# A change to a kernel

A Trainium2 kernel in raw Bass. Each change is traced through the code before it is run; then its result is given, and at the end why.

## The inputs

From the reference program:

~~~python
kernel_name = 'mk_vit_tower_postln_d1_tok_img1024_r4_ba3360'
~~~

The reference program's inputs, by name, type and shape:

~~~text
x: float32 [32, 3, 96, 96]
L0_tok_W: float32 [256, 768]
L0_tok_b: float32 [256]
L0_attn_bv_q: float32 [16, 16]
L0_attn_bv_k: float32 [16, 16]
L0_attn_bv_v: float32 [16, 16]
L0_ffn_gate_w: float32 [8, 256]
L0_ffn_gate_b: float32 [8]
L0_ffn_w1: float32 [8, 256, 352]
L0_ffn_b1: float32 [8, 352]
L0_ffn_w3: float32 [8, 256, 352]
L0_ffn_b3: float32 [8, 352]
L0_ffn_w2: float32 [8, 352, 256]
L0_ffn_b2: float32 [8, 256]
L0_ffn_sw1: float32 [256, 352]
L0_ffn_sb1: float32 [352]
L0_ffn_sw3: float32 [256, 352]
L0_ffn_sb3: float32 [352]
L0_ffn_sw2: float32 [352, 256]
L0_ffn_sb2: float32 [256]
~~~

## The kernel

This version passes the check below. Parts that the changes do not touch are left out, as marked.

~~~python
from contextlib import ExitStack
import concourse.bass as bass
from concourse import mybir
F32 = mybir.dt.float32
BF16 = mybir.dt.bfloat16
F32R = mybir.dt.float32r
I32 = mybir.dt.int32
ALU = mybir.AluOpType
ACT = mybir.ActivationFunctionType
AX = mybir.AxisListType
P = 128
EPS = 1e-5
MASKED = -1e30
def vit_layer(nc, patches_T, tok_wT, tok_b, bq, bk, bv_row, gate_wT, gate_b,
              w1, b1, w3, b3, w2, b2, sw1, sw3, sb13_T, sw2, sb2, out):
    K_IN, TOK = patches_T.shape
    D = tok_wT.shape[1]
    IMG = 36
    KC = K_IN // P
    C = D // P
    NH, HD = 16, 16
    HPC = P // HD
    GROUPS = P // 32
    BH = 4
    E, _, HID = w1.shape
    SH = E
    NE = E + 1
    TT = 3 * IMG
    NA = -(-TOK // TT)
    LAST = TOK - (NA - 1) * TT
    CH = 8 * IMG
    CHUNKS = [(s, min(CH, TOK - s)) for s in range(0, TOK, CH)]
    SLICES = [(0, 1), (1, KC // 2), (KC // 2, KC)]
    HALVES = [(0, KC // 2), (KC // 2, KC)]
    NT = TOK // P
    TOP = 2
    DT = 3
    R = (TOP * TOK - E) // P + E
    BATCHES = [(0, DT), (DT, NT - 3), (NT - 3, NT)]
    H2 = 2 * HID
    GRP = 3
    GT = GRP * P
    HC = [(s, min(P, HID - s)) for s in range(0, HID, P)]
    NHC = len(HC)
    h1_dram = nc.dram_tensor("h1_rows", (TOK, D), F32).ap()
    y_dram = nc.dram_tensor("y_rows", (TOP * TOK + R * P, D), F32).ap()
    with ExitStack() as ctx:
        def sb(name, shape, dt=F32):
            return ctx.enter_context(nc.sbuf_tensor(name, shape, dt))
        def sem(name):
            return ctx.enter_context(nc.semaphore(name))
        with ExitStack() as early:
            def split(name, width):
                return early.enter_context(nc.sbuf_tensor(name, [P, KC, width], F32R))
            w_hi, w_lo = split("w_hi", D), split("w_lo", D)
            patch_hi = [split(f"patch_hi{i}", CH) for i in range(2)]
            patch_lo = [split(f"patch_lo{i}", CH) for i in range(2)]
        htok = sb("htok", [P, NA, D])
        h1T = sb("h1T", [P, C, TOK])
        zT = sb("zT", [P, 2, C * TT])
        lex = sb("lex", [P, NT, E])
        probs = sb("probs", [P, NT, E])
        biased = sb("biased", [P, NT, E])
        rank = sb("rank", [P, NT, E])
        hot = sb("hot", [P, TOP, NT, E])
        tmp = sb("tmp", [P, TOP, NT, E])
        place = sb("place", [P, NT, E])
        xT = sb("xT", [P, 2, C * P])
        work = sb("work", [P, 6 * HID])
        hidT = sb("hidT", [P, 2, NHC, P])
        yb = sb("yb", [P, 2, D])
        ident = sb("ident", [P, P])
        ident_bf = sb("ident_bf", [P, P], BF16)
        zeros_tt = sb("zeros_tt", [TT, TT])
        mask_f = sb("mask_f", [TT, TT])
        mask_bf = sb("mask_bf", [TT, TT], BF16)
        before = sb("before", [P, P], BF16)
# ... lines 78 to 105 left out
        hT = hT_acc[:, :].rearrange("p (c t) -> p c t", c=C)
        acc = hT_acc[:, :].rearrange("p (t d) -> p t d", t=NT)
        resid = htok
        gath = sb("gath", [P, KC * TOK])
        patch = gath[:, :].rearrange("p (k t) -> p k t", k=KC)
        xg = gath[:, 0:2 * D].rearrange("p (u d) -> p u d", u=2)
        hsT = gath[:, TOP * NT * D:TOP * NT * D + 2 * NHC * GT].rearrange("p (u m t) -> p u m t", u=2, m=NHC)
        yg = gath[:, 0:TOP * NT * D].rearrange("p (t k d) -> p t k d", t=NT, k=TOP)
        QN = C * HPC * TT
        AN = NH * TT
        VN = NH * 32
        BN = max(2 * (QN + AN + VN), E * H2 + NE * D)
# ... lines 118 to 135 left out
        def route_f(n):
            route_at[0] += n
            return gath[:, route_at[0] - n:route_at[0]]
# ... lines 139 to 145 left out
        rw = sb("rw", [P, TOP, NT])
# ... lines 147 to 170 left out
        eid = sb("eid", [P, R], I32)
        diag = wT[:, :, :].rearrange("p k d -> p (k d)")[:, 0:(NT - DT) * TOP * P].rearrange(
            "p (t k q) -> p t k q", t=NT - DT, k=TOP)
        up1 = work[:, 0:HID]
        up3 = work[:, HID:2 * HID]
# ... lines 176 to 179 left out
        ps_lo = ctx.enter_context(nc.psum_tensor("ps_lo", [P, 4, 512], F32))
        ps_hi = ctx.enter_context(nc.psum_tensor("ps_hi", [P, 4, 512], F32))
# ... lines 182 to 216 left out
        shifted_ready = sem("shifted_ready")
        exp_done = sem("exp_done")
        sel_ready = sem("sel_ready")
        prefix_done = sem("prefix_done")
        in_tile_ready = sem("in_tile_ready")
        ids_ready = sem("ids_ready")
        at_pos_ready = sem("at_pos_ready")
        rw_ready = sem("rw_ready")
        diag_ready = sem("diag_ready")
        index_done = sem("index_done")
        eid_ready = sem("eid_ready")
        spare_ready = sem("spare_ready")
        idx_ready = sem("idx_ready")
        dest_ready = sem("dest_ready")
        xg_loaded = [sem(f"xg_loaded{i}") for i in range(2)]
        xtr_done = sem("xtr_done")
        xT_ready = sem("xT_ready")
        mm1_done = sem("mm1_done")
        sup_done = sem("sup_done")
        sup1_ready = sem("sup1_ready")
        sgated_ready = sem("sgated_ready")
        shid_ready = sem("shid_ready")
        up1_ready = sem("up1_ready")
        up3_ready = sem("up3_ready")
        gated_ready = sem("gated_ready")
        hid_ready = sem("hid_ready")
        htr_done = sem("htr_done")
        hidT_ready = sem("hidT_ready")
        mm2_done = sem("mm2_done")
        y_ready = sem("y_ready")
        resid_ready = sem("resid_ready")
        y_stored = [sem(f"y_stored{i}") for i in range(2)]
        yg_loaded = [sem(f"yg_loaded{i}") for i in range(NT)]
        mix0_ready = sem("mix0_ready")
        mix_ready = sem("mix_ready")
        sum_done = sem("sum_done")
        stats2_ready = sem("stats2_ready")
        mv2_ready = sem("mv2_ready")
        vareps2_ready = sem("vareps2_ready")
        rstd2_ready = sem("rstd2_ready")
        nmr2_ready = sem("nmr2_ready")
        final_ready = [sem(f"final_ready{i}") for i in range(len(BATCHES))]
        out_stored = sem("out_stored")
        SF = 2 * GRP
        UNITS = NT // GRP * NHC
        UF = UNITS - 2
        def shared_place(t):
            return t if t < SF else t + R
        LOOP0 = 4
        LOOP1 = R - 1
        def split_count(n, i):
            return 2 * (i + 1) if n == 0 else 2 * len(SLICES) + 2 * (n - 1) + i + 1
        POOL_FROM = 2
        def bank_pair(i):
            return (i + 1) % 2 if i < UF else (i - UF + 1) % 2
        def y_bank(t):
            return ps_hi[:, 0 if t % 2 == 1 and t != SF - 1 else 3, 0:D]
        def routed_y_bank(r):
            return ps_hi[:, 0 if isinstance(r, int) and r == R - 1 else 3, 0:D]
        def sum_of(t):
            if t < DT:
                return acc[:, t, :]
            banks = [ps_hi[:, 2]] + [ps_lo[:, i] for i in (2, 3, 0, 1)] + [ps_hi[:, 1]]
            return banks[t - DT][:, 0:D]
        def small_inputs():
            return [(bias_d[:, :], tok_b), (qk[:, 0, :], bq), (qk[:, 1, :], bk),
                    (vrow[:, :], bv_row.partition_broadcast(P)),
                    (gwT[:, :, :], gate_wT.rearrange("(c p) e -> p c e", p=P)),
                    (gb[:, :], gate_b.partition_broadcast(P))]
        block = ctx.enter_context(nc.Block())
        @block.sync
        def _(sp):
            s, m = CHUNKS[0]
            for i, (a, b) in enumerate(SLICES):
                sp.dma_start(wT[:, a:b, :],
                             tok_wT[a * P:b * P, :].rearrange("(k p) d -> p k d", p=P)).then_inc(slice_loaded[i], 16)
                sp.dma_start(patch[:, a:b, s:s + m], patches_T[a * P:b * P, s:s + m].rearrange(
                    "(k p) t -> p k t", p=P)).then_inc(slice_loaded[i], 16)
            for n, (s, m) in list(enumerate(CHUNKS))[1:]:
                sp.dma_start(patch[:, :, s:s + m],
                             patches_T[:, s:s + m].rearrange("(k p) t -> p k t", p=P)).then_inc(patch_loaded[n], 16)
                if n == 1:
                    for dst, src in small_inputs():
                        sp.dma_start(dst, src).then_inc(small_loaded, 16)
            full_rows = (HID // P) * P
            sp.dma_start(sb13[:, :, :], sb13_T).then_inc(sbias_loaded, 16)
            for e, (a, c, d) in [(SH, (sw1, sw3, sw2))] + [(e, (w1[e], w3[e], w2[e])) for e in range(E)]:
                for i, w in enumerate((a, c)):
                    sp.dma_start(w13[:, :, e * H2 + i * HID:e * H2 + (i + 1) * HID],
                                 w.rearrange("(c p) n -> p c n", p=P)).then_inc(weights_loaded, 16)
                sp.dma_start(w2s[:, 0:HID // P, e * D:(e + 1) * D],
                             d[0:full_rows, :].rearrange("(c p) n -> p c n", p=P)).then_inc(weights_loaded, 16)
                sp.dma_start(w2s[0:HID - full_rows, NHC - 1, e * D:(e + 1) * D],
                             d[full_rows:HID, :]).then_inc(weights_loaded, 16)
            with sp.Fori(0, NA - 1) as t:
                sp.wait_ge(h1_ready, t + 1)
                sp.dma_start(h1_dram[bass.ds(t * TT, TT), :], htok[0:TT, bass.ds(t, 1), :]).then_inc(h1_stored, 16)
            sp.wait_ge(h1_ready, NA)
            sp.dma_start(h1_dram[(NA - 1) * TT:TOK, :], htok[0:LAST, NA - 1, :]).then_inc(h1_stored, 16)
# ... lines 316 to 327 left out
            for t in range(NT):
                sp.dma_start(yg[:, t, :, :], y_dram[TOP * t * P:TOP * (t + 1) * P, :].rearrange(
                    "(p k) d -> p k d", k=TOP)).then_inc(yg_loaded[t], 16)
            for i, (a, b) in enumerate(BATCHES):
                sp.wait_ge(final_ready[i], b - a)
                sp.dma_start(out[a * P:b * P, :].rearrange("(t p) d -> p t d", p=P),
                             acc[:, a:b, :]).then_inc(out_stored, 16)
            sp.wait_ge(out_stored, 16 * len(BATCHES))
        @block.gpsimd
        def _(pool):
            chain = [0]
            def link(ins):
                chain[0] += 1
                ins.then_inc(pool_chain, 1)
                pool.wait_ge(pool_chain, chain[0])
            nc.gpsimd.memset(half_neg[:, :], -0.5)
            nc.gpsimd.memset(eps[:, :], EPS)
# ... lines 345 to 368 left out
            def inverse_deviation(t, u, rows):
                pool.wait_ge(mv_ready, t + 1)
                nc.gpsimd.tensor_tensor(var_eps[0:rows, u, :], mv[0:rows, u, 1:2], eps[0:rows, :],
                                        ALU.add).then_inc(vareps_ready, 1)
                pool.wait_ge(vareps_ready, t + 1)
                nc.gpsimd.tensor_tensor(rstd[0:rows, u, :], var_eps[0:rows, u, :], half_neg[0:rows, :],
                                        ALU.pow).then_inc(rstd_ready, 1)
            nc.gpsimd.iota(idx[:, :], [[P, R]], base=TOP * TOK, channel_multiplier=1).then_inc(pool_chain, 1)
            pool.wait_ge(pool_chain, chain[0] + 1)
            nc.gpsimd.tensor_copy(spare[:, :], idx[:, :]).then_inc(spare_ready, 1)
            for i in range(2):
                nc.gpsimd.memset(vt[i][:, :], 0.0).then_inc(vt_cleared, 1)
            a, b = HALVES[1]
            for n, (s, m) in list(enumerate(CHUNKS))[POOL_FROM:]:
                pool.wait_ge(patch_loaded[n], 16)
                pool.wait_ge(hi_ready, split_count(n, 1))
                pool.wait_ge(embed_done, C * (n - 1))
                nc.gpsimd.tensor_tensor(patch_lo[n % 2][:, a:b, 0:m], patch[:, a:b, s:s + m],
                                        patch_hi[n % 2][:, a:b, 0:m], ALU.subtract).then_inc(pool_lo_ready, 1)
            with pool.Fori(0, NA - 2, 2) as t:
                inverse_deviation(t, 0, TT)
                inverse_deviation(t + 1, 1, TT)
            inverse_deviation(NA - 1, 0, LAST)
            pool.wait_ge(sb2_loaded, 16)
            pool.wait_ge(resid_loaded, 16)
            for g in range(NT // GRP):
                r = resid[:, g * GRP:(g + 1) * GRP, :]
                nc.gpsimd.tensor_tensor(r, r, b2b[:, SH * D:(SH + 1) * D].unsqueeze(1).broadcast_to([P, GRP, D]),
                                        ALU.add).then_inc(resid_ready, 1)
            def gather(r):
                if r >= 2:
                    pool.wait_ge(xg_loaded[r % 2], 16 * (r // 2))
                    pool.wait_ge(xtr_done, r - 1)
                nc.gpsimd.indirect_dma_start(
                    out=xg[:, r % 2, :], out_offset=None, in_=h1_dram,
                    in_offset=bass.IndirectOffsetOnAxis(ap=idx[:, r:r + 1], axis=0),
                ).then_inc(xg_loaded[r % 2], 16)
            def scatter(r):
                pool.wait_ge(y_ready, SF + r + 1)
                nc.gpsimd.indirect_dma_start(
                    out=y_dram, out_offset=bass.IndirectOffsetOnAxis(ap=dest[:, r:r + 1], axis=0),
                    in_=yb[:, r % 2, :], in_offset=None,
                ).then_inc(y_stored[r % 2], 16)
            nc.gpsimd.memset(ids[:, 0:NT, 2 * R:3 * R], 0.0)
            pool.wait_ge(in_tile_ready, 1)
            nc.gpsimd.tensor_tensor(ids[:, :, 0:R], in_tile,
                                    part_f[:, :].unsqueeze(1).broadcast_to([P, TOP * NT, R]), ALU.mult)
            for k in range(TOP):
                nc.gpsimd.tensor_tensor(ids[:, k * NT:(k + 1) * NT, R:2 * R], in_tile[:, k * NT:(k + 1) * NT, :],
                                        iota_f[:, 0:NT].unsqueeze(2).broadcast_to([P, NT, R]), ALU.mult)
            nc.gpsimd.tensor_copy(ids[:, NT:2 * NT, 2 * R:3 * R], in_tile[:, NT:2 * NT, :]).then_inc(ids_ready, 1)
            pool.wait_ge(h1_stored, 16 * NA)
            pool.wait_ge(idx_ready, 1)
            LAG = 5
            for r in range(R + LAG):
                if r < R:
                    gather(r)
                if r == LAG:
                    pool.wait_ge(dest_ready, 1)
                if r >= LAG:
                    scatter(r - LAG)
            for i, (a, b) in enumerate(BATCHES):
                pool.wait_ge(mv2_ready, b)
                nc.gpsimd.tensor_tensor(var_eps2[:, a:b], mv2[:, a:b, 1], eps[:, :].broadcast_to([P, b - a]),
                                        ALU.add).then_inc(vareps2_ready, 1)
                pool.wait_ge(vareps2_ready, i + 1)
                nc.gpsimd.tensor_tensor(rstd2[:, a:b], var_eps2[:, a:b], half_neg[:, :].broadcast_to([P, b - a]),
                                        ALU.pow).then_inc(rstd2_ready, 1)
                pool.wait_ge(rstd2_ready, i + 1)
                nc.gpsimd.tensor_tensor(nmr2[:, a:b], mv2[:, a:b, 0], rstd2[:, a:b],
                                        ALU.mult).then_inc(nmr2_ready, 1)
                pool.wait_ge(nmr2_ready, 2 * i + 1)
                nc.gpsimd.tensor_tensor(nmr2[:, a:b], nmr2[:, a:b], neg_one[:, :].broadcast_to([P, b - a]),
                                        ALU.mult).then_inc(nmr2_ready, 1)
        @block.scalar
        def _(act):
            def keep_hT(n):
                s, m = CHUNKS[n]
                for c in range(C):
                    act.wait_ge(embed_done, C * n + c + 1)
                    nc.scalar.activation(hT[:, c, s:s + m], ps_hi[:, (n % 2) * C + c, 0:m], ACT.Identity,
                                         bias=bias_d[:, c:c + 1]).then_inc(hT_ready, 1)
            def sigmoid(t, u, rows):
                if not isinstance(t, int) or t >= 2:
                    act.wait_ge(av_done, t - 1)
                banks = NH // BH // C
                for c in range(C):
                    act.wait_ge(scores_done, t * C + c + 1)
                    nc.scalar.activation(
                        att[u][0:rows, c * banks:(c + 1) * banks, 0:BH * rows],
                        ps_lo[0:rows, c * banks:(c + 1) * banks, 0:BH * rows],
                        ACT.Sigmoid).then_inc(sig_done, 1)
            def keep_h1T(t, rows):
                act.wait_ge(h1tr_done, t + 1)
                nc.scalar.activation(h1T[:, :, bass.ds(t * TT, rows)],
                                     ps_hi[:, 3, 0:C * rows].rearrange("p (c t) -> p c t", c=C),
                                     ACT.Copy).then_inc(h1T_ready, 1)
            for i, (a, b) in enumerate(SLICES):
# ... lines 467 to 494 left out
            def shared_up1(i):
                rows, u, m = HC[i % NHC][1], bank_pair(i), i % NHC
                act.wait_ge(sup_done, i + 1)
                if i >= 2:
                    act.wait_ge(sgated_ready, i - 1)
                if i == UF:
                    act.wait_ge(gated_ready, R)
                    act.wait_ge(hid_ready, R)
                nc.scalar.activation(sup1[0:rows, u, :], ps_lo[0:rows, 2 * u, 0:GT], ACT.Identity,
                                     bias=sb13[0:rows, 0, m:m + 1]).then_inc(sup1_ready, 1)
            def shared_silu(i):
                rows, u, g, m = HC[i % NHC][1], bank_pair(i), i // NHC, i % NHC
                act.wait_ge(sgated_ready, i + 1)
                if i == 2 * NHC:
                    act.wait_ge(mm2_done, GRP)
                nc.scalar.activation(hsT[0:rows, g % 2, m, :], sgated[0:rows, u, :],
                                     ACT.Silu).then_inc(shid_ready, 1)
# ... lines 512 to 523 left out
            def keep_xT(r, u):
                act.wait_ge(xtr_done, r + 1)
                if not isinstance(r, int) or r >= 2:
                    act.wait_ge(mm1_done, r - 1)
                nc.scalar.activation(xT[:, u, :], ps_hi[:, 0, 0:C * P], ACT.Copy).then_inc(xT_ready, 1)
            def silu(r, u):
                act.wait_ge(gated_ready, r + 1)
                if not isinstance(r, int) or r >= 2:
                    act.wait_ge(htr_done, r - 1)
                nc.scalar.activation(hid[:, u, :], gated[:, u, :], ACT.Silu).then_inc(hid_ready, 1)
            def keep_hidT(r, u):
                act.wait_ge(htr_done, r + 1)
                if not isinstance(r, int) or r >= 2:
                    act.wait_ge(mm2_done, SF + r - 1)
                nc.scalar.activation(hidT[:, u, 0:NHC - 1, :], ps_hi[:, 1, 0:(NHC - 1) * P], ACT.Copy)
                rows = HC[-1][1]
                nc.scalar.activation(hidT[0:rows, u, NHC - 1, :], ps_hi[0:rows, 1, (NHC - 1) * P:NHC * P],
                                     ACT.Copy).then_inc(hidT_ready, 1)
            def step(r, u):
                if not isinstance(r, int) or r + 1 < R:
                    keep_xT(r + 1, 1 - u)
                if not isinstance(r, int) or r >= 1:
                    keep_hidT(r - 1, 1 - u)
                silu(r, u)
            def diagonals(t):
                act.wait_ge(rw_ready, 1)
                for k in range(TOP):
                    nc.scalar.activation(diag[:, t - DT, k, :], ident[:, :], ACT.Copy,
                                         scale=rw[:, k, t:t + 1]).then_inc(diag_ready, 1)
            keep_xT(0, 0)
            for r in range(LOOP0):
# ... lines 555 to 574 left out
        def _(dve):
            chain = [0]
            def link(ins):
                chain[0] += 1
                ins.then_inc(dve_chain, 1)
                dve.wait_ge(dve_chain, chain[0])
            v = nc.vector
            def keep_rest(rest, x, hi, done):
                dve.wait_ge(hi_ready, done)
                v.tensor_tensor(rest, x, hi, ALU.subtract).then_inc(lo_ready, 1)
            def rest_of_chunk(n):
                s, m = CHUNKS[n]
                dve.wait_ge(patch_loaded[n], 16)
                for i, (a, b) in enumerate(HALVES if n < POOL_FROM else HALVES[:1]):
                    if n >= 2:
                        dve.wait_ge(half_done, n - 1)
                    keep_rest(patch_lo[n % 2][:, a:b, 0:m], patch[:, a:b, s:s + m], patch_hi[n % 2][:, a:b, 0:m],
                              split_count(n, i))
# ... lines 593 to 614 left out
            def queries(t, u, rows):
                for c in range(C):
                    if not isinstance(t, int) or t >= 2:
                        dve.wait_ge(scores_done, t * C - (C - c) - 1)
                    v.tensor_tensor(qx[u][:, c, :, 0:rows],
                                    hT[:, bass.ds(c, 1), bass.ds(t * TT, rows)].broadcast_to([P, HPC, rows]),
                                    sel_qk[:, c, :].unsqueeze(2).broadcast_to([P, HPC, rows]),
                                    ALU.mult).then_inc(q_ready, 1)
            def values(t, u, rows):
                if isinstance(t, int) and t == 0:
# ... lines 625 to 635 left out
            def residual(t, u, rows):
                dve.wait_ge(av_done, t + 1)
                if not isinstance(t, int) or t >= 2:
                    dve.wait_ge(ztr_done, t - 1)
                v.tensor_tensor(zT[:, u, 0:C * rows].rearrange("p (c t) -> p c t", c=C),
                                ps_hi[:, 0, 0:C * rows].rearrange("p (c t) -> p c t", c=C),
                                hT[:, :, bass.ds(t * TT, rows)], ALU.add).then_inc(zT_ready, 1)
            def moments(t, u, rows):
                dve.wait_ge(ztr_done, t + 1)
                v.bn_stats(stats[0:rows, u, :], ps_hi[0:rows, 1, 0:D]).then_inc(stats_ready, 1)
                dve.wait_ge(consts_ready, 1)
                dve.wait_ge(stats_ready, t + 1)
                v.bn_aggr(mv[0:rows, u, :], stats[0:rows, u, :]).then_inc(mv_ready, 1)
            def normalise(t, u, rows):
                dve.wait_ge(rstd_ready, t + 1)
                v.tensor_scalar(htok[0:rows, bass.ds(t, 1), :], ps_hi[0:rows, 1, 0:D],
                                mv[0:rows, u, 0:1], rstd[0:rows, u, :], ALU.subtract,
                                ALU.mult).then_inc(h1_ready, 1)
            def tile(t, u, rows, next_rows, after_rows=TT):
                if after_rows:
                    queries(t + 2, u, after_rows)
                if next_rows:
                    values(t + 1, 1 - u, next_rows)
                if not isinstance(t, int) or t >= 1:
                    moments(t - 1, 1 - u, TT)
                residual(t, u, rows)
                if not isinstance(t, int) or t >= 1:
                    normalise(t - 1, 1 - u, TT)
# ... lines 664 to 692 left out
            def compare():
                other = biased[:, :, :].unsqueeze(2).broadcast_to([P, NT, E, E])
                own = biased[:, :, :].unsqueeze(3).broadcast_to([P, NT, E, E])
                v.tensor_tensor(pair_a[:, :, :, :], other, own, ALU.is_gt)
                link(v.tensor_tensor(pair_b[:, :, :, :], other, own, ALU.is_equal))
            def select():
                link(v.tensor_tensor(pair_b[:, :, :, :], pair_b[:, :, :, :],
                                     tri_i[:, :, :].unsqueeze(1).broadcast_to([P, NT, E, E]), ALU.mult))
                link(v.tensor_tensor(pair_a[:, :, :, :], pair_a[:, :, :, :], pair_b[:, :, :, :], ALU.add))
                link(v.tensor_reduce(rank[:, :, :], pair_a[:, :, :, :], AX.X, ALU.add))
                v.tensor_scalar(sel[:, 0:NT, :], rank[:, :, :], float(TOP), None, ALU.is_lt).then_inc(sel_ready, 1)
                for k in range(TOP):
                    last = v.tensor_scalar(hot[:, k, :, :], rank[:, :, :], float(k), None, ALU.is_equal)
                link(last)
                link(v.tensor_tensor(tmp[:, :, :, :], hot[:, :, :, :],
                                     probs[:, :, :].unsqueeze(1).broadcast_to([P, TOP, NT, E]), ALU.mult))
                v.tensor_reduce(rw[:, :, :], tmp[:, :, :, :], AX.X, ALU.add).then_inc(rw_ready, 1)
            def gate(r, u):
                e = dve.value_load(eid[0:1, bass.ds(r, 1)], min_val=0, max_val=E - 1)
# ... lines 712 to 714 left out
                for i, (dst, done) in enumerate(((up1, up1_ready), (up3, up3_ready))):
                    v.tensor_tensor(dst, ps_lo[:, u * 2 + i, 0:HID], b13[:, bass.ds(e * H2 + i * HID, HID)],
                                    ALU.add).then_inc(done, 1)
                dve.wait_ge(up1_ready, r + 1)
                dve.wait_ge(up3_ready, r + 1)
                if isinstance(r, int) and r == 0:
                    dve.wait_ge(shid_ready, UF)
                if not isinstance(r, int) or r >= 2:
                    dve.wait_ge(hid_ready, r - 1)
                v.tensor_tensor(gated[:, u, :], up1, up3, ALU.mult).then_inc(gated_ready, 1)
            def keep_y(r, u):
                dve.wait_ge(mm2_done, SF + r + 1)
                e = dve.value_load(eid[0:1, bass.ds(r, 1)], min_val=0, max_val=E - 1)
                if not isinstance(r, int) or r >= 2:
                    dve.wait_ge(y_stored[u], r // 2 * 16 if isinstance(r, int) else (r - u) * 8)
                v.tensor_tensor(yb[:, u, :], routed_y_bank(r), b2b[:, bass.ds(e * D, D)],
                                ALU.add).then_inc(y_ready, 1)
            def shared_gate(i):
                rows, u, m = HC[i % NHC][1], bank_pair(i), i % NHC
                dve.wait_ge(sup1_ready, i + 1)
                if i >= 2:
                    dve.wait_ge(shid_ready, i - 1)
                if i == UF:
                    dve.wait_ge(hid_ready, R)
                    dve.wait_ge(htr_done, R)
                v.scalar_tensor_tensor(out=sgated[0:rows, u, :], in0=ps_lo[0:rows, 2 * u + 1, 0:GT],
                                       scalar=sb13[0:rows, 1, m:m + 1], in1=sup1[0:rows, u, :],
                                       op0=ALU.add, op1=ALU.mult).then_inc(sgated_ready, 1)
            def keep_shared(t):
                dve.wait_ge(mm2_done, shared_place(t) + 1)
                dve.wait_ge(resid_ready, t // GRP + 1)
                v.tensor_tensor(acc[:, t, :], y_bank(t), resid[:, t, :], ALU.add).then_inc(y_ready, 1)
            def step(r, u):
                gate(r, u)
                if not isinstance(r, int) or r >= 2:
                    keep_y(r - 2, u)
            def find_slots():
                dve.wait_ge(prefix_done, 1)
                count = ps_hi[:, 2, NT * E:NT * E + E]
                link(v.tensor_tensor(cmp_n[:, :, :], count.unsqueeze(2).broadcast_to([P, E, NT]),
                                     full[:, :].unsqueeze(1).broadcast_to([P, E, NT]), ALU.is_gt))
                link(v.tensor_reduce(ntile[:, :], cmp_n[:, :, :], AX.X, ALU.add))
                link(v.tensor_tensor(cmp_c[:, :, :], ntile[:, :].unsqueeze(1).broadcast_to([P, E, E]),
                                     tri_i[:, :, :], ALU.mult))
                link(v.tensor_reduce(tstart[:, :], cmp_c[:, :, :], AX.X, ALU.add))
                link(v.tensor_scalar(sstart[:, :], tstart[:, :], float(P), None, ALU.mult))
                link(v.tensor_tensor(place[:, :, :], ps_hi[:, 2, 0:NT * E].rearrange("p (t e) -> p t e", e=E),
                                     sstart[:, :].unsqueeze(1).broadcast_to([P, NT, E]), ALU.add))
                dve.wait_ge(rw_ready, 1)
                link(v.tensor_tensor(tmp[:, :, :, :], hot[:, :, :, :],
                                     place[:, :, :].unsqueeze(1).broadcast_to([P, TOP, NT, E]), ALU.mult))
                link(v.tensor_reduce(slot_f[:, :, :], tmp[:, :, :, :], AX.X, ALU.add))
                link(v.tensor_copy(slot[:, :], slot_f[:, :, :].rearrange("p k t -> p (k t)")))
                v.tensor_scalar(slot_hi[:, :], slot[:, :], 7, None, ALU.arith_shift_right)
                link(v.tensor_scalar(slot_lo[:, :], slot[:, :], P - 1, None, ALU.bitwise_and))
                v.tensor_copy(hi_b[:, :], slot_hi[:, :])
                link(v.tensor_copy(lo_b[:, :], slot_lo[:, :]))
                v.tensor_tensor(in_tile, iota_b[:, 0:R].unsqueeze(1).broadcast_to([P, TOP * NT, R]),
                                hi_b[:, :].unsqueeze(2).broadcast_to([P, TOP * NT, R]),
                                ALU.is_equal).then_inc(in_tile_ready, 1)
            def find_experts():
                link(v.tensor_tensor(tend[:, :], tstart[:, :], ntile[:, :], ALU.add))
                link(v.tensor_tensor(cmp_e[:, :, :], iota_f[:, 0:R].unsqueeze(2).broadcast_to([P, R, E]),
                                     tend[:, :].unsqueeze(1).broadcast_to([P, R, E]), ALU.is_ge))
                link(v.tensor_reduce(eid_f[:, :], cmp_e[:, :, :], AX.X, ALU.add))
                link(v.tensor_scalar(eid_c[:, :], eid_f[:, :], float(E - 1), None, ALU.min))
                v.tensor_copy(eid[:, :], eid_c[:, :]).then_inc(eid_ready, 1)
            def positions(k):
                last = v.tensor_tensor(at_pos[:, k * NT:(k + 1) * NT, :],
                                       iota_b[:, :].unsqueeze(1).broadcast_to([P, NT, P]),
                                       lo_b[:, k * NT:(k + 1) * NT].unsqueeze(2).broadcast_to([P, NT, P]),
                                       ALU.is_equal)
                if k == TOP - 1:
                    last.then_inc(at_pos_ready, 1)
            def find_tokens():
                dve.wait_ge(index_done, 1)
                link(v.tensor_copy(idx_f[:, :], ps_hi[:, 2, 0:4 * R]))
                link(v.scalar_tensor_tensor(out=idx_f[:, 0:R], in0=idx_f[:, R:2 * R], scalar=float(P),
                                            in1=idx_f[:, 0:R], op0=ALU.mult, op1=ALU.add))
                dve.wait_ge(spare_ready, 1)
                v.tensor_copy(idx[:, :], idx_f[:, 0:R]).then_inc(idx_ready, 1)
            def find_rows():
                link(v.scalar_tensor_tensor(out=dest_f[:, :], in0=idx_f[:, 0:R], scalar=float(TOP),
                                            in1=idx_f[:, 2 * R:3 * R], op0=ALU.mult, op1=ALU.add))
                link(v.tensor_tensor(dest_f[:, :], dest_f[:, :], spare[:, :], ALU.subtract))
                link(v.tensor_tensor(dest_f[:, :], dest_f[:, :], idx_f[:, 3 * R:4 * R], ALU.mult))
                link(v.tensor_tensor(dest_f[:, :], dest_f[:, :], spare[:, :], ALU.add))
                v.tensor_copy(dest[:, :], dest_f[:, :]).then_inc(dest_ready, 1)
            dve.wait_ge(sbias_loaded, 16)
# ... lines 804 to 817 left out
            shared_gate(5)
            keep_shared(2)
            find_experts()
            find_tokens()
            for i in range(6, UF):
                shared_gate(i)
            keep_shared(3)
            find_rows()
            keep_shared(4)
            dve.wait_ge(eid_ready, 1)
            dve.wait_ge(rbias_loaded, 16 * 3)
            step(0, 0)
            keep_shared(5)
            for r in range(1, LOOP0):
                step(r, r % 2)
            with dve.Fori(LOOP0, LOOP1 - 1, 2) as r:
                step(r, 0)
                step(r + 1, 1)
            for r in range(LOOP1, R):
                step(r, r % 2)
            keep_y(R - 2, (R - 2) % 2)
            shared_gate(UF)
            keep_y(R - 1, (R - 1) % 2)
            shared_gate(UF + 1)
            for t in range(SF, NT - 1):
                keep_shared(t)
            def combine(t):
                dve.wait_ge(yg_loaded[t], 16)
                dve.wait_ge(y_ready, shared_place(t) + 1)
                for k, done in enumerate((mix0_ready, mix_ready)):
                    v.scalar_tensor_tensor(out=acc[:, t, :], in0=yg[:, t, k, :], scalar=rw[:, k, t:t + 1],
                                           in1=acc[:, t, :], op0=ALU.mult, op1=ALU.add).then_inc(done, 1)
                    dve.wait_ge(done, t + 1)
            def moments2(t):
                if t >= DT:
                    dve.wait_ge(sum_done, t - DT + 1)
                v.bn_stats(stats2[:, t, :], sum_of(t)).then_inc(stats2_ready, 1)
                dve.wait_ge(stats2_ready, t + 1)
                v.bn_aggr(mv2[:, t, :], stats2[:, t, :]).then_inc(mv2_ready, 1)
            def finish(i):
                dve.wait_ge(rstd2_ready, i + 1)
                for t in range(NT - 2, NT):
                    v.tensor_scalar(acc[:, t, :], sum_of(t), mv2[:, t, 0:1], rstd2[:, t:t + 1],
                                    ALU.subtract, ALU.mult).then_inc(final_ready[i], 1)
            for t in range(DT):
                combine(t)
                moments2(t)
                if t == 0:
                    keep_shared(NT - 1)
            for t in range(DT, NT):
                moments2(t)
            finish(len(BATCHES) - 1)
        @block.tensor
        def _(pe):
            mm = nc.tensor.matmul
            def embed(n):
                s, m = CHUNKS[n]
                if n >= 2:
                    pe.wait_ge(hT_ready, C * (n - 1))
                for i, (a, b) in enumerate(SLICES if n == 0 else HALVES):
                    pe.wait_ge(hi_ready, split_count(n, i))
                    if n >= POOL_FROM and i == 1:
                        pe.wait_ge(pool_lo_ready, n - POOL_FROM + 1)
                    else:
                        pe.wait_ge(lo_ready, split_count(n, i) - max(0, n - POOL_FROM))
                    for c in range(C):
                        for k in range(a, b):
                            ws = [w[:, k, c * P:(c + 1) * P] for w in (w_hi, w_lo)]
                            ps = [x[n % 2][:, k, 0:m] for x in (patch_hi, patch_lo)]
                            for j, (x, y) in enumerate(((1, 0), (0, 0), (0, 1))):
                                last = mm(ps_hi[:, (n % 2) * C + c, 0:m], ws[x], ps[y],
                                          start=(k == 0 and j == 0), stop=(k == KC - 1 and j == 2))
                        if b == KC:
                            last.then_inc(embed_done, 1)
                        elif b == KC // 2 and c == C - 1:
                            last.then_inc(half_done, 1)
            def scores(t, rows):
                for b in range(NH // BH):
                    c, h = b * BH // HPC, b * BH % HPC
                    if h == 0:
                        pe.wait_ge(q_ready, C * t + c + 1)
                        if t >= 1:
                            pe.wait_ge(sig_done, C * (t - 1) + c + 1)
                    bank = ps_lo[0:rows, b, 0:BH * rows].rearrange("p (h q) -> p h q", h=BH)
                    mm(bank, ident_bf[0:rows, 0:rows],
                       mask_bf[0:rows, 0:rows].unsqueeze(1).broadcast_to([rows, BH, rows]), start=True, stop=False)
                    last = mm(bank, hT[:, c, t * TT:t * TT + rows], qx[t % 2][:, c, h:h + BH, 0:rows],
                              start=False, stop=True)
                    if h + BH == HPC:
                        last.then_inc(scores_done, 1)
            def to_tokens(t, rows):
                if t >= 1:
                    pe.wait_ge(v_ready, t)
                for c in range(C):
                    last = nc.tensor.transpose(ps_hi[0:rows, 2, c * P:(c + 1) * P], hT[:, c, bass.ds(t * TT, rows)],
                                               ident[:, :])
                last.then_inc(tr_done, 1)
            def attend(t, u, rows):
# ... lines 916 to 918 left out
                for c in range(C):
                    pe.wait_ge(sig_done, C * t + c + 1)
                    for j in range(2):
                        for g in range(GROUPS):
                            h = (c * GROUPS + g) * 2 + j
                            x = h % BH * rows
                            last = mm(ps_hi[32 * g:32 * g + 32, 0, c * rows:(c + 1) * rows],
                                      vt[u][0:rows, h * 32:(h + 1) * 32], att[u][0:rows, h // BH, x:x + rows],
                                      start=(j == 0), stop=(j == 1))
                last.then_inc(av_done, 1)
            def z_transpose(t, u, rows):
                pe.wait_ge(zT_ready, t + 1)
                if t >= 1:
                    pe.wait_ge(h1_ready, t)
                for c in range(C):
                    last = nc.tensor.transpose(ps_hi[0:rows, 1, c * P:(c + 1) * P],
                                               zT[:, u, c * rows:(c + 1) * rows], ident[:, :])
                last.then_inc(ztr_done, 1)
            def h1_transpose(t, rows):
                pe.wait_ge(h1_ready, t + 1)
                if not isinstance(t, int) or t >= 1:
                    pe.wait_ge(h1T_ready, t)
                for c in range(C):
                    last = nc.tensor.transpose(ps_hi[:, 3, c * rows:(c + 1) * rows],
                                               htok[0:rows, bass.ds(t, 1), c * P:(c + 1) * P], ident[0:rows, 0:rows])
                last.then_inc(h1tr_done, 1)
            def logits(t):
                pe.wait_ge(h1T_ready, t + 1)
                lo, hi = t * TT // P, (TOK if t == NA - 1 else (t + 1) * TT) // P
                for k in range(lo, hi):
                    for c in range(C):
                        last = mm(ps_hi[:, 2, D + k * E:D + (k + 1) * E], h1T[:, c, k * P:(k + 1) * P], gwT[:, c, :],
                                  start=(c == 0), stop=(c == C - 1))
                if t == NA - 1:
                    last.then_inc(logits_done, 1)
            def x_transpose(r, u):
                if isinstance(r, int) and r == 0:
                    pe.wait_ge(y_ready, SF - 2)
                pe.wait_ge(xg_loaded[u], 16 * (r // 2 + 1) if isinstance(r, int) else (r - u + 2) * 8)
                if not isinstance(r, int) or r >= 1:
                    pe.wait_ge(xT_ready, r)
                for c in range(C):
                    last = nc.tensor.transpose(ps_hi[:, 0, c * P:(c + 1) * P],
                                               xg[:, u, c * P:(c + 1) * P], ident[:, :])
                last.then_inc(xtr_done, 1)
            def up(r, u):
                e = pe.value_load(eid[0:1, bass.ds(r, 1)], min_val=0, max_val=E - 1)
                pe.wait_ge(xT_ready, r + 1)
                if isinstance(r, int) and r < 2:
                    pe.wait_ge(sgated_ready, UF)
                else:
                    pe.wait_ge(gated_ready, r - 1)
                for i in range(2):
                    for c in range(C):
                        last = mm(ps_lo[:, u * 2 + i, 0:HID], xT[:, u, c * P:(c + 1) * P],
                                  w13[:, c, bass.ds(e * H2 + i * HID, HID)], start=(c == 0), stop=(c == C - 1))
                last.then_inc(mm1_done, 1)
            def hid_transpose(r, u):
                pe.wait_ge(hid_ready, r + 1)
                if not isinstance(r, int) or r >= 1:
                    pe.wait_ge(hidT_ready, r)
                for j, (s, m) in enumerate(HC):
                    last = nc.tensor.transpose(ps_hi[0:m, 1, j * P:(j + 1) * P], hid[:, u, s:s + m], ident[:, :])
                last.then_inc(htr_done, 1)
            def down(r, u):
                e = pe.value_load(eid[0:1, bass.ds(r, 1)], min_val=0, max_val=E - 1)
                pe.wait_ge(hidT_ready, r + 1)
                if isinstance(r, int) and r == R - 1:
                    pe.wait_ge(xT_ready, R)
                else:
                    pe.wait_ge(y_ready, SF + r)
                for j, (s, m) in enumerate(HC):
                    last = mm(routed_y_bank(r), hidT[0:m, u, j, :], w2s[0:m, j, bass.ds(e * D, D)],
                              start=(j == 0), stop=(j == NHC - 1))
                last.then_inc(mm2_done, 1)
            def step(r, u):
                up(r, u)
                if not isinstance(r, int) or r + 1 < R:
                    x_transpose(r + 1, 1 - u)
                if not isinstance(r, int) or r >= 1:
                    hid_transpose(r - 1, 1 - u)
                if not isinstance(r, int) or r >= 2:
                    down(r - 2, u)
            def shared_up(i, halves=(0, 1)):
                g, m, u = i // NHC, i % NHC, bank_pair(i)
                s, rows = HC[m]
                if i < 2:
                    pe.wait_ge(sig_done, C * NA)
                elif i < UF:
                    pe.wait_ge(sgated_ready, i - 1)
                else:
                    pe.wait_ge(gated_ready, R - 1 + i - UF)
                for j in halves:
                    at = SH * H2 + j * HID + s
                    for c in range(C):
                        last = mm(ps_lo[0:rows, 2 * u + j, 0:GT], w13[:, c, at:at + rows],
                                  h1T[:, c, g * GT:(g + 1) * GT], start=(c == 0), stop=(c == C - 1))
                    if j == 1:
                        last.then_inc(sup_done, 1)
            def shared_down(t):
                g, x = t // GRP, t % GRP * P
                pe.wait_ge(shid_ready, NHC * (g + 1))
                if t == 0:
                    pe.wait_ge(h1T_ready, NA)
                elif t == 1:
                    pe.wait_ge(zT_ready, NA)
                elif t < SF - 1:
                    pe.wait_ge(y_ready, t - 1)
                elif t == SF - 1:
                    pe.wait_ge(y_ready, t)
                elif t < SF + 2:
                    pe.wait_ge(y_ready, SF + R)
                else:
                    pe.wait_ge(y_ready, t + R - 1)
                for j, (s, m) in enumerate(HC):
                    last = mm(y_bank(t), hsT[0:m, g % 2, j, x:x + P], w2s[0:m, j, SH * D:(SH + 1) * D],
                              start=(j == 0), stop=(j == NHC - 1))
                last.then_inc(mm2_done, 1)
            def prefix():
                pe.wait_ge(sel_ready, 1)
                mm(ps_hi[:, 2, 0:(NT + 1) * E], before[:, :], sel[:, :, :], start=True, stop=False)
                for t in range(NT):
                    last = mm(ps_hi[:, 2, (t + 1) * E:(NT + 1) * E].rearrange("p (t e) -> p t e", e=E), ones_bf[:, :],
                              sel[:, t, :].unsqueeze(1).broadcast_to([P, NT - t, E]), start=False, stop=(t == NT - 1))
                last.then_inc(prefix_done, 1)
            def slot_tokens():
                pe.wait_ge(at_pos_ready, 1)
                pe.wait_ge(ids_ready, 1)
                for i in range(TOP * NT):
                    last = mm(ps_hi[:, 2, 0:4 * R], at_pos[:, i, :], ids[:, i, :], start=(i == 0),
                              stop=(i == TOP * NT - 1))
                last.then_inc(index_done, 1)
# ... lines 1051 to 1094 left out
            for i in range(6, UF):
                shared_up(i)
            shared_down(3)
            shared_down(4)
            pe.wait_ge(eid_ready, 1)
            x_transpose(0, 0)
            shared_down(5)
            x_transpose(1, 1)
            up(0, 0)
            up(1, 1)
            x_transpose(2, 0)
            hid_transpose(0, 0)
            for r in range(2, LOOP0):
                step(r, r % 2)
            with pe.Fori(LOOP0, LOOP1 - 1, 2) as r:
                step(r, 0)
                step(r + 1, 1)
            for r in range(LOOP1, R):
                step(r, r % 2)
            def begin_sum(t):
                pe.wait_ge(y_ready, shared_place(t) + 1)
                mm(sum_of(t), ident[:, :], acc[:, t, :], start=True, stop=False)
            def end_sum(t):
                pe.wait_ge(yg_loaded[t], 16)
                for k in range(TOP):
                    last = mm(sum_of(t), diag[:, t - DT, k, :], yg[:, t, k, :], start=False, stop=(k == TOP - 1))
                last.then_inc(sum_done, 1)
            shared_up(UF)
            hid_transpose(R - 1, (R - 1) % 2)
            down(R - 2, (R - 2) % 2)
            pe.wait_ge(diag_ready, TOP * (NT - DT))
            begin_sum(DT)
            down(R - 1, (R - 1) % 2)
            shared_up(UF + 1)
            pe.wait_ge(sgated_ready, UNITS - 1)
            begin_sum(DT + 1)
            begin_sum(DT + 2)
            for t in range(SF, NT):
                shared_down(t)
            pe.wait_ge(sgated_ready, UNITS)
            for t in range(DT + 3, NT):
                begin_sum(t)
            for t in range(DT, NT):
                end_sum(t)
_IN = ["patches_T", "tok_wT", "tok_b", "bq", "bk", "bv_row", "gate_wT", "gate_b", "w1", "b1", "w3", "b3",
       "w2", "b2", "sw1", "sw3", "sb13_T", "sw2", "sb2"]
def kernel(**inputs):
    import numpy as np
    import concourse.bacc as bacc
    from concourse.bass_utils import run_bass_kernel_spmd
    a = {n.replace("L0_", ""): np.asarray(x) for n, x in inputs.items()}
    B, C, H, W = a["x"].shape
    PS = 16
    h, w = H // PS, W // PS
    D = a["tok_W"].shape[0]
    laid = {
        "patches_T": a["x"].reshape(B, C, h, PS, w, PS).transpose(1, 3, 5, 0, 2, 4).reshape(C * PS * PS, B * h * w),
        "tok_wT": a["tok_W"].T,
        "tok_b": a["tok_b"].reshape(D // P, P).T,
        "bq": a["attn_bv_q"].reshape(D // P, P).T,
        "bk": a["attn_bv_k"].reshape(D // P, P).T,
        "bv_row": a["attn_bv_v"].reshape(D),
        "gate_wT": a["ffn_gate_w"].T,
        "sb13_T": np.stack([np.pad(a["ffn_" + n], (0, -len(a["ffn_" + n]) % P)).reshape(-1, P).T
                            for n in ("sb1", "sb3")], axis=1),
        **{n: a["ffn_" + n] for n in _IN[7:] if n != "sb13_T"},
    }
    nc = bacc.Bacc("TRN2", target_bir_lowering=False, num_devices=1)
    arrays, args = {}, []
    for n in _IN:
        x = np.ascontiguousarray(laid[n])
        arrays[f"in_{n}"] = x
        args.append(nc.dram_tensor(f"in_{n}", x.shape, mybir.dt.from_np(x.dtype), kind="ExternalInput").ap())
    out = nc.dram_tensor("out", (B * h * w, D), F32, kind="ExternalOutput").ap()
    vit_layer(nc, *args, out)
    r = run_bass_kernel_spmd(nc, [arrays], core_ids=[0])
    return r.results[0]["out"].reshape(B, h * w, D)
~~~

## The check

Each version is built for the chip and then run in the instruction-level simulator with its race detector on. The run must end, and the outputs must be finite and agree with the reference within bounds. A version can fail by a data race, a semaphore race, a deadlock, NaN or inf, wrong values, a read of memory that it has not written, or a refusal by the build. The simulator fills memory that was never written with NaN and refuses most reads of bytes that still belong to an earlier tile. The race detector takes semaphore waits and drains, with what follows from them, as order. Queue order serves between TensorE's matmuls and transposes, except in the row-tile case below; on another engine it does not order a compute instruction's write after an earlier compute instruction's read, whatever the distance. It also counts as data races, when nothing orders them, two engines on one PSUM bank and 32-partition quadrant, reads included; two matmuls from different row tiles of one tiling mode into one bank and quadrant; and two Pool instructions in which different Q7 cores both read or both write the same 16 partitions, the cores being counted from each operand's start partition. A wait on an engine's compute instruction covers its earlier compute instructions. Most reads of SBUF or PSUM bytes last written under another tensor's name are refused, padding included.

## Change 1, to the kernel above

~~~diff
--- before.py
+++ after.py
@@ -34,9 +34,10 @@
     HALVES = [(0, KC // 2), (KC // 2, KC)]
     NT = TOK // P
     TOP = 2
-    DT = 3
+    VT = 3
+    DT = 4
     R = (TOP * TOK - E) // P + E
-    BATCHES = [(0, DT), (DT, NT - 3), (NT - 3, NT)]
+    BATCHES = [(0, VT), (VT, NT - 3), (NT - 3, NT)]
     H2 = 2 * HID
     GRP = 3
     GT = GRP * P
@@ -250,6 +251,9 @@
         mix0_ready = sem("mix0_ready")
         mix_ready = sem("mix_ready")
         sum_done = sem("sum_done")
+        weighted_ready = sem("weighted_ready")
+        pair_ready = sem("pair_ready")
+        pool_sum_ready = sem("pool_sum_ready")
         stats2_ready = sem("stats2_ready")
         mv2_ready = sem("mv2_ready")
         vareps2_ready = sem("vareps2_ready")
@@ -276,7 +280,7 @@
         def sum_of(t):
             if t < DT:
                 return acc[:, t, :]
-            banks = [ps_hi[:, 2]] + [ps_lo[:, i] for i in (2, 3, 0, 1)] + [ps_hi[:, 1]]
+            banks = [ps_hi[:, 2]] + [ps_lo[:, i] for i in (2, 3, 0, 1)]
             return banks[t - DT][:, 0:D]
         def small_inputs():
             return [(bias_d[:, :], tok_b), (qk[:, 0, :], bq), (qk[:, 1, :], bk),
@@ -427,6 +431,17 @@
                     pool.wait_ge(dest_ready, 1)
                 if r >= LAG:
                     scatter(r - LAG)
+            for t in range(VT, DT):
+                pool.wait_ge(yg_loaded[t], 16)
+                pool.wait_ge(rw_ready, 1)
+                for k in range(TOP):
+                    nc.gpsimd.tensor_tensor(yg[:, t, k, :], yg[:, t, k, :], rw[:, k, t:t + 1].broadcast_to([P, D]),
+                                            ALU.mult).then_inc(weighted_ready, 1)
+                pool.wait_ge(weighted_ready, TOP * (t - VT + 1))
+                nc.gpsimd.tensor_tensor(yg[:, t, 0, :], yg[:, t, 0, :], yg[:, t, 1, :], ALU.add).then_inc(pair_ready, 1)
+                pool.wait_ge(pair_ready, t - VT + 1)
+                pool.wait_ge(y_ready, shared_place(t) + 1)
+                nc.gpsimd.tensor_tensor(acc[:, t, :], acc[:, t, :], yg[:, t, 0, :], ALU.add).then_inc(pool_sum_ready, 1)
             for i, (a, b) in enumerate(BATCHES):
                 pool.wait_ge(mv2_ready, b)
                 nc.gpsimd.tensor_tensor(var_eps2[:, a:b], mv2[:, a:b, 1], eps[:, :].broadcast_to([P, b - a]),
@@ -851,6 +866,8 @@
             def moments2(t):
                 if t >= DT:
                     dve.wait_ge(sum_done, t - DT + 1)
+                elif t >= VT:
+                    dve.wait_ge(pool_sum_ready, t - VT + 1)
                 v.bn_stats(stats2[:, t, :], sum_of(t)).then_inc(stats2_ready, 1)
                 dve.wait_ge(stats2_ready, t + 1)
                 v.bn_aggr(mv2[:, t, :], stats2[:, t, :]).then_inc(mv2_ready, 1)
@@ -859,12 +876,12 @@
                 for t in range(NT - 2, NT):
                     v.tensor_scalar(acc[:, t, :], sum_of(t), mv2[:, t, 0:1], rstd2[:, t:t + 1],
                                     ALU.subtract, ALU.mult).then_inc(final_ready[i], 1)
-            for t in range(DT):
+            for t in range(VT):
                 combine(t)
                 moments2(t)
                 if t == 0:
                     keep_shared(NT - 1)
-            for t in range(DT, NT):
+            for t in range(VT, NT):
                 moments2(t)
             finish(len(BATCHES) - 1)
         @block.tensor
~~~

### Trace

1. Hunks in order.
 - Constants: `VT = 3` is new and `DT` goes from 3 to 4. BATCHES now use VT.
 - Three semaphores are added: weighted_ready, pair_ready, pool_sum_ready.
 - `sum_of` loses `ps_hi[:, 1]`.
 - Pool gains a block over `range(VT, DT)` that touches `yg[:, 3]`, `rw` and `acc[:, 3]`.
 - `moments2` gains a wait on pool_sum_ready.
 - The DVE loops now split at VT instead of DT.
 - Unedited users of DT also shift: `diag` (width NT-DT), `diagonals`, `begin_sum`, `end_sum`, and the PE tail with `begin_sum(DT)`, `begin_sum(DT + 1)`, `begin_sum(DT + 2)` and `range(DT + 3, NT)`.

2. Sizes. The old `sum_of` had six banks for t-DT with DT=3, which fits NT=9, so TOK=1152. The groups are NT//GRP = 3 and `SF = 2 * GRP` = 6. The batches are (0,3), (3,6), (6,9), the same as before. R stays symbolic. New sums on PE cover t = 4..8, five tiles for five banks: ps_hi 2, then ps_lo 2, 3, 0, 1. No index runs past the list.

3. Is the Pool block legal? Operands are `yg` and `acc` in SBUF and `rw[:, k, 3:4]` broadcast to [P, D]. None is in PSUM, which the Trainium skill's PSUM page forbids to GpSimd. The multiplies for k=0 and k=1 write disjoint columns. `pool.wait_ge(weighted_ready, TOP * (t - VT + 1))` is 2, reached after both. The add into yg[:, 3, 0] gives pair_ready 1, awaited before the sum into acc. Each RAW is closed by a wait. Every operand starts at partition 0, so each core stays on its own 16 partitions.

4. Who writes these bytes first? `yg[:, 3]` comes from SP's load, and `pool.wait_ge(yg_loaded[t], 16)` takes the full DMA count. `rw` comes from DVE under `rw_ready`, also waited. `acc[:, 3]` is written by `keep_shared(3)`, and the Pool waits for y_ready >= shared_place(3)+1 = 4. The DVE order is keep_shared 0, 1, 2, 3 before any `keep_y`, so the fourth increment is keep_shared(3). Ordered.

5. Does anybody else use tile 3 meanwhile? `combine` on DVE covers 0..2. `begin_sum` and `end_sum` start at 4. `moments2(3)` takes `elif t >= VT` and waits for pool_sum_ready >= 1, and `sum_of(3)` is now `acc[:, 3, :]`. That reader is ordered behind the Pool. The normalisation of this tile on ScalarE lies in lines left out. It would follow rstd2, which follows mv2.

6. Pool order against the statistics: the new block stands before the wait `mv2_ready, b` for batch 0. DVE for tiles 0..2 needs nothing from this block, and the block's own waits (yg_loaded[3], rw_ready, y_ready 4) need nothing from batch 0. No cycle here. `diag` is sized (NT-DT) = 5 tiles, and PE waits for TOP*5 = 10 diag_ready increments. The caller of `diagonals` is in left-out lines, presumably iterating from DT.

7. PE tail with numbers. `begin_sum(t)` first does `pe.wait_ge(y_ready, shared_place(t) + 1)`, with `shared_place(t)` returning t if t < SF, else t + R.
 - `begin_sum(DT)` = begin_sum(4): waits for y_ready 5. Bank ps_hi 2.
 - `begin_sum(DT + 1)` = begin_sum(5): waits for 6. Bank ps_lo 2.
 - `begin_sum(DT + 2)` = begin_sum(6): 6 is not below SF, so shared_place is 6+R and the wait is y_ready >= R+7. Bank ps_lo 3.
 Before the change the last of these was begin_sum(5), with a wait of 6.

8. Question: can y_ready reach R+7 at that point? The increments are one per `keep_shared` and one per `keep_y`. The DVE has issued keep_shared 0..5 (6) and keep_y 0..R-1 (R), giving R+6. The next is `keep_shared(6)` from `for t in range(SF, NT - 1)`. It begins with `dve.wait_ge(mm2_done, shared_place(t) + 1)` = mm2_done >= R+7.

9. Who raises mm2_done? The `shared_down` and `down` calls. Before `begin_sum(DT + 2)` PE has run shared_down 0..5 (6) and down 0..R-1 (R), giving R+6. The next increment comes from `shared_down(6)` in `for t in range(SF, NT)`, which stands after `begin_sum(DT + 2)` in PE's program. The wait sits on the PE stream, so PE does not get to shared_down(6).

10. Is there another source? The left-out DVE lines 804 to 817 precede `shared_gate(5)`, and `keep_shared(2)` follows, so they hold keep_shared 0 and 1, already counted. A spare increment there would contradict thresholds such as `y_ready, SF + r + 1` in `scatter`. The count R+6 also agrees with `pe.wait_ge(y_ready, SF + R)` in shared_down(6), which expects exactly R+6 before tile 6. The cycle is therefore closed: PE waits for y_ready R+7, DVE waits for mm2_done R+7, and each is produced only behind the other's wait.

11. Could anything stop the run earlier? Bank reuse by begin_sum(4) on ps_hi 2 and begin_sum(5) on ps_lo 2 keeps the same order as the old first two sums: diag_ready precedes the first and `sgated_ready, UNITS - 1` precedes the second. The dropped ps_hi 1 only removes a use. The Pool block can run before the stall and was found ordered in steps 3 to 5. The later begin_sum(7) and (8) on ps_lo 0 and 1 are never reached.

12. Forecast: the Pool arithmetic is well guarded. Raising DT moved `begin_sum(DT + 2)` from tile 5 to tile 6, whose shared output PE produces only later in its own stream. That stall occurs on every schedule, and no printed race or space fault comes before it. PE and DVE should wait for ever, with SP and the final outputs behind them.

Verdict before the run: it deadlocks (chance of passing: 2 in 100).

### Result

The version deadlocked.

~~~text
DeadlockException: Deadlock detected!
simulate(): machine quiescent with 28 timeline(s) still parked — deadlock:
  core 0 I-149: parked on SemWait { wait: SyncWait { sync_type: semaphore, id: 194, ant_name: Some("final_ready0"), wait_mode: sem_ge_imm, wait_value: Some(3), wait_reg: None }, receive_overhead_ns: 0 }
  core 0 I-1530: parked on SemWait { wait: SyncWait { sync_type: semaphore, id: 169, ant_name: Some("mm2_done"), wait_mode: sem_ge_imm, wait_value: Some(32), wait_reg: None }, receive_overhead_ns: 11 }
  core 0 I-2978: parked on SemWait { wait: SyncWait { sync_type: semaphore, id: 170, ant_name: Some("y_ready"), wait_mode: sem_ge_imm, wait_value: Some(32), wait_reg: None }, receive_overhead_ns: 29 }
  core 0 I-464: parked on SemWait { wait: SyncWait { sync_type: semaphore, id: 190, ant_name: Some("mv2_ready"), wait_mode: sem_ge_imm, wait_value: Some(3), wait_reg: None }, receive_overhead_ns: 35 }
[cut]
~~~

## Trying a fix

Steps 7 to 10 found this fault. With R = 25, the y_ready 32 in the message is the R+7 wait of begin_sum(6), and mm2_done 32 is the wait of keep_shared(6). The repair must issue begin_sum(6) after shared_down(6).

~~~diff
--- before.py
+++ after.py
@@ -1146,9 +1146,8 @@
             pe.wait_ge(sgated_ready, UNITS - 1)
             begin_sum(DT + 1)
-            begin_sum(DT + 2)
             for t in range(SF, NT):
                 shared_down(t)
             pe.wait_ge(sgated_ready, UNITS)
-            for t in range(DT + 3, NT):
+            for t in range(DT + 2, NT):
                 begin_sum(t)
             for t in range(DT, NT):
~~~

shared_down(6) and shared_down(7) need y_ready 31, which exists, so keep_shared(6) gives 32 and PE passes shared_down(8) and begin_sum(6). Bank ps_lo 3 is free by the sgated_ready waits, and banks 0 and 1 still follow UNITS. Every begin_sum still precedes its end_sum. The remaining risk is a second fault behind the stall: the left-out diagonals calls and final normalisation on ScalarE likely follow DT and BATCHES, but neither is printed. Chance of passing: 87 in 100.

The patched version passed the check.

The run confirms that moving the seed of tile 6 behind the `shared_down` loop ends the stall, and that no second fault follows; the patched version was not run on a chip. It cures the fault and keeps the Pool sum of tile 3. The seed of tile 6 is back where the first kernel had it, as `begin_sum(DT + 3)` with `DT = 3`, behind the `shared_down` loop and `sgated_ready, UNITS`. Its bank was ps_lo 0 there and is ps_lo 3 now, which `sgated_ready, UNITS - 1` already frees. The left-out lines on which the forecast guessed passed unchanged.

## Why change 1 failed

The rule comes from the code: an engine's stream stops at its wait, so a wait must not depend on work that the same stream issues later. In the passing kernel DT was 3, so the unedited `begin_sum(DT + 2)` named tile 5, whose y_ready threshold of 6 was already met. The hang page of the Trainium skill lists unsatisfiable semaphore waits as a cause of hangs, so a chip would likely hang too (not run).

The trace in hindsight. The forecast was right, and by the real cause; steps 7 to 10 decided it. Step 10 rested partly on left-out DVE lines for keep_shared 0 and 1, and the parked waits fit its count. Step 6 guessed the caller of `diagonals`, and step 5 left tile 3's normalisation to unseen lines. The failing run bears on the first: the PE wait lies past `pe.wait_ge(diag_ready, TOP * (NT - DT))`, so the ten increments had come. It does not settle the second, but the patched version passed with both unchanged. The Pool wait on mv2_ready shows that the new Pool block had issued and moved on, as step 6 argued.

To carry over. When a constant that splits work between engines is changed, re-evaluate every unedited call using it, such as `begin_sum(DT + 2)`, and check that its wait can be met by increments whose own producers are not issued behind it on the same engine.
